# A change to a kernel

A Trainium2 kernel in raw Bass. Each change is traced through the code before it is run; then its result is given, and at the end why.

## The inputs

From the reference program:

~~~python
kernel_name = 'mk_gnn_preln_d2_gnn_r8_1e8d78'
~~~

The reference program's inputs, by name, type and shape:

~~~text
x: float32 [3750, 256]
src: int32 [120000]
dst: int32 [120000]
edge_type_8: int32 [120000]
L0_gnn_conv_weights: float32 [8, 4, 256, 64]
L0_gnn_attn_l: float32 [8, 4, 64]
L0_gnn_attn_r: float32 [8, 4, 64]
L0_gnn_h_bias: float32 [256]
L1_gnn_basis: float32 [4, 256, 256]
L1_gnn_comp: float32 [8, 4]
L1_gnn_loop_w: float32 [256, 256]
L1_gnn_h_bias: float32 [256]
L1_gnn_ln_gamma: float32 [256]
L1_gnn_ln_beta: float32 [256]
~~~

## The kernel

This version passes the check below. Parts that the changes do not touch are left out, as marked.

~~~python
from contextlib import ExitStack
import concourse.bass as bass
import numpy as np
from concourse import mybir
N, E, D, NREL, NH, HD = 3750, 120000, 256, 8, 4, 64
NB = 30
TAIL = N - (NB - 1) * 128
PAIRS = (E + NB * 255) // 256
CH = 2 * PAIRS
G = 32
KT = -(-CH // 128)
PAD = KT * 128 - CH
GROUPS = [(PAD, G - PAD)] + [(k, G) for k in range(G, KT * 128, G)]
SLOTS = E // 128 + NB
TWOS = (SLOTS - NB) // 2 * 2
GROUPS1 = [(k, min(G, SLOTS - k)) for k in range(0, SLOTS, G)]
UNITS = [(k, 2) for k in range(0, TWOS, 2)] + [(k, 1) for k in range(TWOS, SLOTS)]
ENT = 2 * NB + 1
BY_SP = [56 * j + 55 for j in range(17)]
BY_ACT = []
ER, EC = 125, 960
PARTS = (slice(0, 112), slice(112, ER))
EP = E + 128
ROW0 = D + NH
WIDE = NREL * (ROW0 + NH)
CW = 424
FAR = 1048576.0
NEG = -1e30
CUT = 1e31
BIG = float(2.0**100)
F32, I32, BF16, FR = mybir.dt.float32, mybir.dt.int32, mybir.dt.bfloat16, mybir.dt.float32r
UPPER = -4096
ND = 5
CUTS = 15
SIGNS = 21
TURN = 22
ALU = mybir.AluOpType
ACT = mybir.ActivationFunctionType
AX = mybir.AxisListType.X
VE, SE, SYE = mybir.EngineType.DVE, mybir.EngineType.Activation, mybir.EngineType.SP
def program(nc, x, src, dst, et, w0, al, ar, hb0, basis, comp, loopw, hb1, gam, bet, out):
    tab0 = nc.dram_tensor("tab0", [NB * 128 * NREL, ROW0], F32).ap()
    tab1 = nc.dram_tensor("tab1", [NB * 128 * NREL, D], F32).ap()
    w1d = [nc.dram_tensor(f"w1d{i}", [128, 2, 2304], F32).ap() for i in range(2)]
    sdst = nc.dram_tensor("sdst", [EP, 1], F32).ap()
    skey = nc.dram_tensor("skey", [EP, 1], F32).ap()
    okey = nc.dram_tensor("okey", [E], F32).ap()
    place = nc.dram_tensor("place", [N, 1], F32).ap()
    dlt = nc.dram_tensor("dlt", [KT * 128, 128], BF16).ap()
    typ = nc.dram_tensor("typ", [KT * 128, 128], BF16).ap()
    qd = nc.dram_tensor("qd", [KT * 128, 127], F32).ap()
    maskd = nc.dram_tensor("maskd", [6, KT, 4, 4, G], F32).ap()
    rtot = nc.dram_tensor("rtot", [ER], F32).ap()
    ctx = ExitStack()
    with ctx:
        def sb(name, shape, dt=F32):
            return ctx.enter_context(nc.sbuf_tensor(name, shape, dt))
        def sem(name):
            return ctx.enter_context(nc.semaphore(name))
        def over(name, shape, dt, at):
            return nc.alloc_sbuf_tensor_at(name, shape, dt, offset=at)[tuple(slice(None) for _ in shape)]
        X = sb("X", [128, NB, D])
        acc_at = nc.sbuf_base
        ACC = sb("ACC", [128, NB * ROW0])
        z_at = nc.sbuf_base
        Z = sb("Z", [128, 2 * G * ROW0])
        FE = Z[:, :].rearrange("p (s k f) -> p s k f", s=2, f=ROW0)
        STF = Z[:, 0:2 * NREL * ROW0].rearrange("p (s n) -> p s n", s=2)
        ST = [Z[:, a:a + 2 * NREL * ROW0].rearrange("p (s r f) -> p s r f", s=2, f=ROW0) for a in (0, G * ROW0)]
        z0 = 2 * NREL * ROW0
        W0 = Z[:, z0:z0 + 4096].rearrange("p (c n) -> p c n", c=2)
        BAS = Z[:, z0 + 4096:z0 + 6144].rearrange("p (c b o) -> p c b o", c=2, b=4)
        PRD = Z[:, z0 + 6144:z0 + 8192]
        oh_at = nc.sbuf_base
        OHZ = sb("OHZ", [128, 2 * G * 128])
        OH = OHZ[:, :].rearrange("p (s k d) -> p s k d", s=2, d=128)
        ERB = ACC[:, 6656:6656 + NB * 32]
        DLB = OHZ[:, G * 128:].bitcast(BF16).rearrange("p (s k e) -> p s k e", s=2, e=128)
        ALR = (OHZ[:, 4800:6848], Z[:, z0 + 4096:z0 + 6144])
        DN, SN, TN, KN, JN = (OHZ[0:ER, EC * i:EC * (i + 1)] for i in range(5))
        TK = OHZ[:, 4800:5824].rearrange("p (t e) -> p t e", e=128)
        TL = OHZ[:, 5824:6848].rearrange("p (t e) -> p t e", e=128)
        H = OHZ[:, 6848:7360].rearrange("p (s f) -> p s f", s=2)
        H1 = OHZ[:, 6144:6912].rearrange("p (s f) -> p s f", s=3)
        MR = OHZ[0:48, 7360:7872].rearrange("p (g h k) -> p g h k", g=4, h=4)
        er3_at = nc.sbuf_base
        ER3 = sb("ER3", [128, 3, NB * 32], BF16)
        idb = sb("idb", [128, 128], BF16)
        dl_at = nc.sbuf_base
        DL = sb("DL", [128, KT * 128], BF16)
        KI = sb("KI", [128, KT * 128], I32)
        td_at = nc.sbuf_base
        TD = sb("TD", [128, KT, 128])
        TY = TD[:, :, :].rearrange("p t e -> p (t e)").bitcast(BF16).rearrange("p (s c) -> p s c", s=2)
        iob = sb("iob", [128, 128])
        IDX = sb("IDX", [128, 130])
        before, ident, after = IDX[:, 0:128], IDX[:, 1:129], IDX[:, 2:130]
        ones = sb("ones", [128, 128])
        rows = sb("rows", [128, 4, D])
        cmp_ = sb("cmp", [128, 32])
        wel = sb("wel", [128, 2, 64])
        weh = sb("weh", [128, 2, 64], FR)
        wex = sb("wex", [128, 2, 64], FR)
        WH = (over("wh0", [128, 2, WIDE], FR, acc_at), over("wh1", [128, 2, 2048], FR, z_at + 4 * 4160))
        WX = (over("wx0", [128, 2, WIDE], FR, z_at + 4 * z0 + 32768), over("wx1", [128, 2, 2048], FR, z_at))
        WL = (over("wlh", [128, 2, 256], FR, td_at), over("wlx", [128, 2, 256], FR, td_at + 2048))
        HX = (over("hx0", [128, 2, 2, 256], FR, acc_at + 8 * WIDE), over("hx1", [128, 2, 2, 256], FR, z_at + 4 * 12480))
        HXA = over("hxa", [128, 2, ND, 256], FR, dl_at)
        ELB = sb("ELB", [128, ND, 32])
        MT = ACC[:, 5632:7680]
        st6 = sb("st6", [128, NB, 6])
        mv = sb("mv", [128, NB, 2])
        ve = sb("ve", [128, NB])
        sd = sb("sd", [128, NB])
        rs = sb("rs", [128, NB])
        nmr = sb("nmr", [128, NB])
        dn4 = sb("dn4", [128, 2, 4])
        rc4 = sb("rc4", [128, 2, 4])
        H0 = sb("H0", [128, 2, D])
        HM = (H0, OHZ[:, 5632:6144].rearrange("p (s f) -> p s f", s=2))
        sm = sb("sm", [128, 2, NB])
        io30 = sb("io30", [128, NB])
        kid = sb("kid", [128, KT])
        cnp = sb("cnp", [128, 32])
        stt = sb("stt", [128, NB + 1])
        nbf = sb("nbf", [128, NB])
        nbi = sb("nbi", [128, NB], I32)
        nch = sb("nch", [128, NB])
        inc = sb("inc", [128, NB])
        zer = sb("zer", [128, NB])
        bse = sb("bse", [128, NB])
        t830 = sb("t830", [128, KT, NB])
        bk = sb("bk", [128, KT])
        lo = sb("lo", [128, KT])
        off = sb("off", [128, KT])
        offi = sb("offi", [128, KT], I32)
        bkc = sb("bkc", [128, KT])
        bkt = sb("bkt", [KT, 128])
        b260 = sb("b260", [KT, 64], I32)
        b32 = sb("b32", [KT, 64], I32)
        erm_at = nc.sbuf_base
        ERM = sb("ERM", [128, 1024])
        HXL = over("hxl", [128, 2, 256], FR, erm_at + 2048)
        TLB = ERM[:, 0:512].bitcast(BF16).rearrange("p (t e) -> p t e", e=128)
        TYB = ERM[:, 512:1024].bitcast(BF16).rearrange("p (t e) -> p t e", e=128)
        LW = [ERM[:, 512 * i:512 * i + 512].rearrange("p (c o) -> p c o", c=2) for i in range(2)]
        erg_at = nc.sbuf_base
        ERG = sb("ERG", [128, G // 2, 96], BF16)
        TI = OHZ[:, 1920:2944].bitcast(I32).rearrange("p (t e) -> p t e", e=128)
        E61 = ERG[:, :, :].rearrange("p q r -> p (q r)").bitcast(F32)
        t61 = E61[:, 0:KT * ENT].rearrange("p (t e) -> p t e", e=ENT)
        end61, base61, blk61 = (E61[:, KT * ENT + ENT * i:KT * ENT + ENT * i + ENT] for i in range(3))
        off1 = sb("off1", [128, KT])
        offi1 = sb("offi1", [128, KT], I32)
        lo1 = sb("lo1", [128, KT])
        unit_at = bkt[:, :].bitcast(I32)
        TDF = TD[:, :, :].rearrange("p t e -> p (t e)")
        pid = sb("pid", [128, 2], I32)
        own = sb("own", [128, 2])
        key16 = sb("key16", [128, 16])
        pick = sb("pick", [128, 16])
        EV = sb("EV", [128, G * 4])
        E2 = sb("E2", [128, G * 4])
        QQ = sb("QQ", [128, 129])
        FW = sb("FW", [128, 128])
        BW = sb("BW", [128, 128])
        MX = sb("MX", [128, 128])
        ZR = sb("ZR", [128, 128])
        EX = sb("EX", [128, 128])
        PK = sb("PK", [128, 2])
        RV = sb("RV", [1, 2, 128])
        mk_at = nc.sbuf_base
        MK = sb("MK", [1, 6, 128])
        ROWKEY = over("rowkey", [128, KT * 128], I32, er3_at)
        QROWS = [over(f"qs{i}", [128, D], F32, erg_at + 1024 * i) for i in range(3)] + \
                [over(f"qa{i}", [128, D], F32, mk_at + 1024 * i) for i in range(3)]
        MA = sb("MA", [128, 6, KT])
        MB = sb("MB", [128, 4, KT])
        MC = sb("MC", [128, 2, KT])
        sf = sb("sf", [1, 128])
        tb = sb("tb", [1, 128])
        CF = sb("CF", [1, 2, 128])
        CC = sb("CC", [128, 2])
        g4 = sb("g4", [1, 8, 4])
        sp4 = sb("sp4", [1, 4])
        F4 = sb("F4", [128, 4])
        nxi = sb("nxi", [ER, 1], I32)
        nxt = sb("nxt", [ER, 1])
        vio = sb("vio", [1, 1])
        flag = sb("flag", [1, 1], I32)
        qi = ERM[0:ER, 0:256].bitcast(I32).rearrange("p (a q) -> p a q", a=2)
        qf_ = ERM[0:ER, 256:768].rearrange("p (a q) -> p a q", a=4)
        qc = sb("qc", [ER, 8])
        qn = sb("qn", [ER, 2], I32)
        qs = FW[0:ER, 0:60].rearrange("p (a n) -> p a n", a=2)
        PB = [ctx.enter_context(nc.psum_tensor(f"PB{i}", [128, 512], F32)) for i in range(8)]
        q_c, q_a = [sem(f"q_c{i}") for i in range(2)], [sem(f"q_a{i}") for i in range(2)]
        q_l, q_g, q_s, q_p = ([sem(f"q_{n}{i}") for i in range(2)] for n in "lgsp")
        q_0, q_1 = sem("q_0"), sem("q_1")
        def sort_if_needed(e):
            di, dr = qi[:, 1, 0:1], qi[:, 0, 0:ER]
            drf, eq, tree, lower = (qf_[:, i, :] for i in range(4))
            dcf, tot, rank, cnt, new, key, last, pos = (qc[:, i:i + 1] for i in range(8))
            def hold(s, to):
                e.wait_ge(s, to)
                e.sem_inc(q_1, 1)
            def chain(s, base):
                done = [0]
                def link(ins):
                    ins.then_inc(s, 1)
                    done[0] += 1
                    hold(s, base + done[0])
                return link, done
            def total(link, to):
                w = 64
                while w:
                    link(e.tensor_tensor(tree[:, 0:w], tree[:, 0:w], tree[:, w:2 * w], ALU.add))
                    w //= 2
                link(e.tensor_copy(to, tree[:, 0:1]))
            def piece(i, second):
# ... lines 221 to 291 left out
        s_m, s_w1p, s_er, s_dp, s_nx, s_mt, s_mr = (sem(f"s_{n}") for n in ("m", "w1p", "er", "dp", "nx", "mt", "mr"))
        s_tu, s_sc, s_ty, s_es, s_oh, s_pick, s_eg = (sem(f"s_{n}") for n in ("tu", "sc", "ty", "es", "oh", "pick", "eg"))
        s_e2, s_et, s_pk, s_row, s_rv, s_cf, s_cc = (sem(f"s_{n}") for n in ("e2", "et", "pk", "row", "rv", "cf", "cc"))
        s_z, s_fx, s_mx, s_zr, s_xr, s_wt, s_fm1, s_ff, s_ef = (
            sem(f"s_{n}") for n in ("z", "fx", "mx", "zr", "xr", "wt", "fm1", "ff", "ef"))
        s_sr, s_pair, s_add, s_acc, s_o1, s_ge, s_id, s_ap, s_pl = (
# ... lines 298 to 311 left out
        d_dlt, d_qd, d_mk = (sem(f"d_{n}") for n in ("dlt", "qd", "mk"))
        d_tab = [sem(f"d_tab{i}") for i in range(2)]
        d_gm, d_gq = sem("d_gm"), sem("d_gq")
        d_dlb = [sem(f"d_dlb{i}") for i in range(2)]
# ... lines 316 to 322 left out
        NG = len(GROUPS)
        full = (NB - 1) * 128
        XS = ((0, 2), (2, 6), (6, 14), (14, 22), (22, NB - 1))
        NORMS = [(0, 2), (2, 6)] + [(a, a + 3) for a in range(6, NB, 3)]
        NPAIR = CH // 2
        NUNIT = len(UNITS)
        FIN = 11
        def x_of(k):
            return next((i for i, (a, b) in enumerate(XS) if k < b), len(XS))
        def norm_of(b):
            return next(i for i, (a, c) in enumerate(NORMS) if b < c) + 1
        def hx_of(layer, b, i):
            return HXA[:, i, b, :] if layer == 0 and b < ND else HX[layer][:, i, b % 2, :]
        def product_no(layer, b, j):
            if layer == 0 and b < ND:
                return 4 * b + j + 1 if j < 4 else 4 * ND + b + 1
            return 5 * b + j + 1 if layer == 0 else 5 * NB + 4 * b + j + 1
        def last_product(layer, b):
            return product_no(layer, b, 4 if layer == 0 else 3)
        def h_of(layer, b):
            return H[:, b % 2, :] if layer == 0 else H1[:, b % 3, :]
        def reuses_hx(layer, b):
            return b > 1 and (layer == 1 or b >= ND + 2)
        def pair_no(g, q):
            return (GROUPS[g][0] - PAD) // 2 + q
        def units_before(k):
            return sum(a < k for a, n in UNITS)
        def units_of(g):
            k0, n = GROUPS1[g]
            return range(units_before(k0), units_before(k0 + n))
        def quarters(g):
            return -(-GROUPS[g][1] // 8)
        def batch_no(g, c):
            return sum(quarters(i) for i in range(g)) + c // 8
        def halves(g):
            return 2 if GROUPS[g][1] > 4 else 1
        def scored(g, half):
            return sum(halves(i) for i in range(g)) + half + 1
        def all_scored(g):
            return scored(g, halves(g) - 1)
        def mask_loads(g):
            return 1 if GROUPS[g][1] == G else 4
        def added_in_turn(g):
            return 0 if GROUPS[g][1] <= 8 else 9 if g == NG - 1 else 4
        def cuts(g):
            return (6, 10, 14) if g == NG - 1 else (5, 8, 11)
        def landed(layer, g, k):
            if layer == 0:
                return d_fe[g % 2][0], sum(16 * GROUPS[i][1] for i in range(g % 2, g + 1, 2))
            before = sum(16 * GROUPS[i][1] for i in range(g % 2, NG, 2)) if k == 0 else 0
            return d_fe[g % 2][k], before + sum(16 * (part(i, c) == k) for i in range(g % 2, g + 1, 2) for c in range(GROUPS1[i][1])
                                               if not direct(GROUPS1[i][0] + c))
        def part(g, c):
            return c // 4 if g == len(GROUPS1) - 1 else c // 8
        def direct(k):
            return k in BY_SP or k in BY_ACT
        def place_of(k):
            by = BY_SP if k in BY_SP else BY_ACT
            i = by.index(k)
            return 3 * (by is BY_ACT) + i % 3, i // 3
        def unit_of(k):
            return next(u for u, (a, n) in enumerate(UNITS) if a <= k < a + n)
        def rows_of(g, k):
            c = GROUPS1[g][0] + k
            return QROWS[place_of(c)[0]][:, :] if direct(c) else FE[:, g % 2, k, 0:D]
        def row_loads(e, engine, by, i, first, last):
            c = by[i]
            slot, use = place_of(c)
            if i >= 3:
                e.wait_ge(s_pair, NPAIR + unit_of(by[i - 3]) + 1)
            for p in range(first, last, 16):
                at = nc.values_load_multi_w_load_instructions(
                    ROWKEY[c % 128:c % 128 + 1, c // 128 * 128 + p:c // 128 * 128 + p + 16], engines=[engine],
                    min_val=0, max_val=NB * 128 * NREL - 1, skip_runtime_bounds_check_because=
                    "a key is 8 times a node plus a type, or one of the padding's below 30000")[1]
                for r, v in enumerate(at):
                    e.dma_start(QROWS[slot][p + r:p + r + 1, :], tab1[bass.ds(v, 1), :]).then_inc(d_q[slot], 16)
        def alone(b):
            return b % 5 in (0, 2)
        def so_far(b, kind):
            return sum(alone(k) == kind for k in range(b + 1))
        class Order:
            def __init__(self, own):
                self.own, self.count, self.past = own, {}, []
            def of(self, s=None):
                s = s or self.own
                self.count[s.num] = n = self.count.get(s.num, 0) + 1
                self.past = [(s, n), *self.past[:1]]
                return s, 1
            def last(self, k=1):
                return self.past[k - 1]
        def head_rows(n):
            return (lambda t: t.rearrange("p (h k) -> p h k", h=4),
                    lambda t: t.rearrange("p (h k) -> p h k", h=4)[:, :, 0],
                    lambda t: t.rearrange("p (h k) -> p h k", h=4)[:, :, n - 1])
# ... lines 418 to 420 left out
        def bank(p):
            return PB[rings[0][p % 4] if p < NPAIR else rings[1][(p - NPAIR) % 5]]
        def features(t, j):
            return t[:, 2 * ROW0 * j:2 * ROW0 * (j + 1)].rearrange("p (r f) -> p r f", f=ROW0)[:, :, 0:D]
        def two(t):
            return t.rearrange("p (r f) -> p r f", f=D)
        def heads(t):
            return t[:, :, 0:NREL * ROW0].rearrange("p c (r f) -> p c r f", f=ROW0)[:, :, :, D:ROW0]
        def stores(layer, b):
            return 16 * (NB // 2 * layer + b // 2 + 2 * layer * (b % 2))
        def by_chunk(t):
            return t.rearrange("(t p) -> p t", p=128)
# ... lines 433 to 435 left out
        def _(sp):
            def load_x(i):
                a, b = XS[i]
                sp.dma_start(X[:, a:b, :], x[a * 128:b * 128, :].rearrange("(b p) f -> p b f", p=128)).then_inc(d_x[i], 16)
# ... lines 440 to 470 left out
            for layer in range(2):
                to = (tab0, tab1)[layer].rearrange("(b p r) f -> b p r f", p=128, r=NREL)
                for b in range(NB):
# ... lines 474 to 486 left out
                    if b == NB - 1:
                        sp.wait_ge(s_e0, i + 1)
                        first, second = ((0, 3), (3, 6)) if layer == 0 else ((0, 4), (4, 6))
                        for k, rel in ((1, first), (3 - layer, second)):
                            sp.wait_ge(s_ev, 3 * i + k)
                            sp.dma_start(to[b][:, rel[0]:rel[1], :], ST[layer][:, b % 2, rel[0]:rel[1], 0:(ROW0, D)[layer]]
                                         ).then_inc(d_tab[b % 2], 16)
                        sp.wait_ge(s_ev, 3 * i + 3)
                        if layer == 0:
                            sp.wait_ge(s_tl, i + 1)
                        sp.dma_start(to[b][:, 6:8, :], ST[layer][:, b % 2, 6:8, 0:(ROW0, D)[layer]]).then_inc(d_tab[b % 2], 16)
                        continue
                    sp.wait_ge(s_ev, 3 * i + 3)
# ... lines 500 to 503 left out
                    width = D if layer == 1 or late else ROW0
                    sp.dma_start(to[b][:, :, 0:width], ST[layer][:, b % 2, :, 0:width]).then_inc(d_tab[b % 2], 16)
                    if layer == 0:
                        load_behind(b)
# ... lines 508 to 530 left out
                def load_targets(g):
                    k0, n = GROUPS[g]
                    sp.dma_start(DLB[:, g % 2, 0:n, :].rearrange("p k e -> p (k e)"),
                                 dlt[k0:k0 + n, :].rearrange("(o k) e -> o (k e)", o=1).to_broadcast([128, n * 128])
                                 ).then_inc(d_dlb[g % 2], 16)
                def load_types(g):
                    k0, n = GROUPS[g]
                    a = -(-n // 8)
                    sp.dma_start(TY[0:32 * a, g % 2, 0:128 * n // a],
                                 typ[k0:k0 + n, :].rearrange("(a k) e -> a (k e)", a=a).unsqueeze(1).to_broadcast([a, 32, 128 * n // a])
                                 ).then_inc(d_ty[g % 2], 16)
                def load_masks(g):
                    k0, n = GROUPS[g]
                    w = 4 // mask_loads(g)
                    for h in range(0, 4, w):
                        sp.dma_start(MK[:, :, n * h:n * h + n * w],
                                     maskd[:, k0 // 128, k0 % 128 // G, h:h + w, k0 % G:k0 % G + n].rearrange("(o i) h k -> o i (h k)", o=1)).then_inc(d_gm, 16)
                def load_steps(g):
                    k0, n = GROUPS[g]
                    sp.dma_start(QQ[0:4 * n, 1:128],
                                 qd[k0:k0 + n, :].unsqueeze(0).to_broadcast([4, n, 127])).then_inc(d_gq, 16)
# ... lines 552 to 562 left out
                for g in range(NG):
# ... lines 564 to 568 left out
                    if g + 2 < NG:
                        sp.wait_ge(s_sc, all_scored(g))
                        load_targets(g + 2)
                        sp.wait_ge(s_ty, all_scored(g))
                        load_types(g + 2)
                for c in range(2):
# ... lines 575 to 580 left out
            for i in range(2):
                sp.wait_ge(d_tab[i], 16 * (NB + 4 * i))
            sp.wait_ge(s_rk, 1)
            sp.wait_ge(s_sc, all_scored(NG - 1))
            for i in range(len(BY_SP)):
                row_loads(sp, SYE, BY_SP, i, 0, 128)
            for b in range(4, NB - 1, 5):
                sp.wait_ge(s_ap, so_far(b, True))
# ... lines 589 to 599 left out
        def _(pool):
# ... lines 601 to 682 left out
            for i in range(2):
                pool.wait_ge(d_tab[i], 16 * (NB // 2 + 2 * i))
                pool.wait_ge(d_w1[i], 32)
            for g in range(NG):
# ... lines 687 to 701 left out
            for i in range(2):
                pool.wait_ge(d_tab[i], 16 * (NB + 4 * i))
            pool.wait_ge(*o.last())
            for g in range(len(GROUPS1)):
# ... lines 706 to 711 left out
        def _(dv):
# ... lines 713 to 726 left out
            def norm_scale(a, b, no):
                dv.wait_ge(*o.last())
                dv.tensor_scalar(ve[:, a:b], mv[:, a:b, 1], 1e-5, None, ALU.add).then_inc(*o.of(s_ve))
                dv.wait_ge(s_sd, no)
                dv.reciprocal(rs[:, a:b], sd[:, a:b]).then_inc(*o.of())
                dv.wait_ge(*o.last())
                dv.scalar_tensor_tensor(nmr[:, a:b], mv[:, a:b, 0], -1.0, rs[:, a:b], ALU.mult,
                                        ALU.mult).then_inc(*o.of(s_nm))
            def first_stats(k):
                dv.wait_ge(d_x[x_of(k)], 16)
                dv.wait_ge(*o.last(2))
                dv.bn_stats(st6[:, k, :], X[:, k, :]).then_inc(*o.of())
                dv.wait_ge(*o.last())
                dv.bn_aggr(mv[:, k, :], st6[:, k, :]).then_inc(*o.of())
            def first_norm(i):
                a, b = NORMS[i]
                for k in range(a, b):
                    first_stats(k)
                norm_scale(a, b, i + 1)
            def split(raw, rest, tmp):
                dv.wait_ge(*o.last())
                dv.tensor_scalar(tmp.bitcast(I32), raw.bitcast(I32), UPPER, None, ALU.bitwise_and).then_inc(*o.of(s_wm))
                dv.wait_ge(*o.last())
                dv.tensor_tensor(rest, raw, tmp, ALU.subtract).then_inc(*o.of(s_wx))
            def flat(t):
                return t.rearrange("p c n -> p (c n)")
# ... lines 753 to 765 left out
            def fold(i):
                a, c, u = i // 4, i // 2 % 2, i % 2
                n, w = slice(1024 * u, 1024 * u + 1024), 32 * a + 16 * u
                dv.wait_ge(s_fm, i + 1)
                dv.wait_ge(*o.last(2))
                dv.tensor_reduce(wel[:, c, w:w + 16], PRD[:, n].rearrange("p (n d) -> p n d", d=HD), AX,
                                 ALU.add).then_inc(*o.of(s_fr))
            def first_columns(layer, b):
                s, i = b % 2, NB * layer + b
                dv.wait_ge(s_mm, product_no(layer, b, 0))
                if b > 1:
                    dv.wait_ge(d_tab[s], stores(layer, b))
                dv.wait_ge(*o.last(2))
                if layer == 0 and b >= ND:
# ... lines 780 to 782 left out
            def split_weights(c, half):
                raw = (PRD, W0[:, 0, :])[c][:, 1024 * half:1024 * half + 1024]
                up = (W0[:, 1, :], BAS[:, :, :, :].rearrange("p c b o -> p (c b o)"))[c][:, 1024 * half:1024 * half + 1024]
                dv.wait_ge(s_w1p, c + 1)
                dv.tensor_scalar(up.bitcast(I32), raw.bitcast(I32), UPPER, None, ALU.bitwise_and).then_inc(*o.of())
                dv.wait_ge(*o.last())
                dv.tensor_tensor(raw, raw, up, ALU.subtract).then_inc(*o.of(s_ws if half else None))
            def split_loop():
                raw, up = (t.rearrange("p c o -> p (c o)") for t in LW)
                dv.wait_ge(d_lw, 16)
                dv.wait_ge(*o.last(2))
                dv.tensor_scalar(up.bitcast(I32), raw.bitcast(I32), UPPER, None, ALU.bitwise_and).then_inc(*o.of())
                dv.wait_ge(*o.last())
                dv.tensor_tensor(raw, raw, up, ALU.subtract).then_inc(*o.of(s_lw))
            def units_first():
                def on(ins):
                    ins.then_inc(*o.of())
                    dv.wait_ge(*o.last())
                def over_chunks(t):
                    return t.unsqueeze(1).to_broadcast([128, KT, ENT])
# ... lines 803 to 916 left out
                def over_chunks(t):
                    return t[:, :].unsqueeze(1).to_broadcast([128, KT, NB])
# ... lines 919 to 1022 left out
            def weights(j):
                n = slice(512 * j, 512 * j + 512)
                dv.wait_ge(d_w[j], 16)
                for c in range(2):
                    i = 2 * j + c
                    if j > 1:
                        dv.wait_ge(s_wh, i - 3)
                    split(two(W0[:, c, n]), features(WX[0][:, c, :], j), two(MT[:, 512 * (i % 4):512 * (i % 4) + 512]))
# ... lines 1031 to 1086 left out
            def load_places(g):
                k0, n = GROUPS[g]
                at = nc.values_load_multi_w_load_instructions(
                    b260[k0 // 128:k0 // 128 + 1, k0 % 128 // 2:(k0 % 128 + n) // 2], engines=[VE],
                    min_val=0, max_val=(NB - 1) * ROW0, skip_runtime_bounds_check_because=
                    "the number of the block is clamped to NB - 1 on the chip")[1]
                for i, v in enumerate(at):
                    places[pair_no(g, i)] = v
# ... lines 1095 to 1103 left out
            def add(i, width, done):
                a = ACC[:, bass.ds(places[i], width)]
                previous = o.last()
                dv.wait_ge(s_pair, done + i + 1)
                dv.tensor_tensor(a, a, bank(done + i)[:, 0:width], ALU.add).wait_op(*previous, "sem-ge").then_inc(*o.of(s_add))
            def types(g):
                n = GROUPS[g][1]
                rows_, w = 32 * -(-n // 8), 64 * min(n, 8)
                dv.wait_ge(d_ty[g % 2], 16 * (g // 2 + 1))
                for i in range(0, 128 * min(n, 8), 512):
                    dv.wait_ge(s_sc, scored(g, i // 512))
                    dv.scalar_tensor_tensor(ERM[0:rows_, i:i + min(512, 2 * w - i)], TY[0:rows_, g % 2, i:i + min(512, 2 * w - i)], own[0:rows_, 1:2],
                                            PB[2 + i // 512][0:rows_, 0:min(512, 2 * w - i)], ALU.is_equal, ALU.mult).then_inc(*o.of(s_ty))
            def onehot0(g, c):
                k0, n = GROUPS[g]
                w = min(8, n - c)
                if g:
                    dv.wait_ge(s_pair, min(pair_no(g - 1, c // 2 + 4), pair_no(g, 0)))
                dv.tensor_tensor(OH[:, 0, c:c + w, :], DL[:, k0 + c:k0 + c + w].unsqueeze(2).to_broadcast([128, w, 128]),
                                 (iob[:, :] if c and g == NG - 1 else lanes).unsqueeze(1).to_broadcast([128, w, 128]), ALU.is_equal).then_inc(*o.of(s_oh))
            def scale_rows(g, c):
                s, n = g % 2, GROUPS[g][1]
                w = min(8, n - c)
                f = FE[:, s, c:c + w, 0:D].rearrange("p k (h d) -> p k h d", h=4)
                weights = PB[5][:, 256:256 + 4 * n].rearrange("p (h k) -> p k h", h=4)[:, c:c + w, :]
                dv.wait_ge(*o.last(2))
                dv.tensor_tensor(f, f, weights.unsqueeze(3).to_broadcast([128, w, 4, HD]),
                                 ALU.mult).then_inc(*o.of(s_sr))
            def attend(g):
# ... lines 1133 to 1164 left out
                L, B = RV[:, 0, 0:R], RV[:, 1, 0:R]
# ... lines 1166 to 1210 left out
                dv.tensor_copy(FE[:, s, 0:n, D:ROW0],
                               PB[5][:, 256:256 + R].rearrange("p (h k) -> p k h", h=4)).then_inc(*o.of(s_ef))
            def rescale(g):
                at = places[pair_no(g, 0)]
# ... lines 1215 to 1300 left out
            def onehot(g):
                k0, n = GROUPS1[g]
                if g >= 2:
                    dv.wait_ge(s_pair, NPAIR + units_before(k0 - G))
                dv.tensor_tensor(OH[:, g % 2, 0:n, :], DL[:, k0:k0 + n].unsqueeze(2).to_broadcast([128, n, 128]),
                                 lanes.unsqueeze(1).to_broadcast([128, n, 128]), ALU.is_equal).then_inc(*o.of(s_o1))
            dv.wait_ge(s_mm, 9 * NB)
            dv.wait_ge(s_hi, 2 * NB)
            dv.wait_ge(*o.last())
            dv.wait_ge(s_kt, KT + 4)
            dv.tensor_copy(lanes, iob[:, :]).then_inc(*o.of())
            dv.tensor_copy(shift, rows[:, 3, :]).then_inc(*o.of())
            dv.tensor_copy(gamma, rows[:, 2, :]).then_inc(*o.of())
            dv.wait_ge(*o.last())
            onehot(0)
            onehot(1)
            def own_rest(b):
                t, m = PB[4][:, 0:D], ERM[:, 256:512]
                dv.wait_ge(s_tr, 2 * NB + b + 1)
                dv.wait_ge(*o.last())
                dv.tensor_scalar(m.bitcast(I32), t.bitcast(I32), UPPER, None, ALU.bitwise_and).then_inc(*o.of(s_hm))
                dv.wait_ge(*o.last())
                dv.tensor_tensor(HXL[:, 1, :], t, m, ALU.subtract).then_inc(*o.of(s_lo))
            def own_product(b):
                a = ACC[:, ROW0 * b:ROW0 * b + D]
                dv.wait_ge(s_mm, 9 * NB + b + 1)
                dv.wait_ge(*o.last())
                dv.tensor_tensor(a, a, PB[4][:, D:2 * D], ALU.add).then_inc(*o.of(s_tl))
            for g in range(len(GROUPS1)):
                if g == NB:
                    own_product(g - 1)
                for n in (2, 1):
                    units = [u for u in units_of(g) if UNITS[u][1] == n]
                    for i in range(0, len(units), 16):
                        load_units(units[i:i + 16])
                        for u in units[i:i + 16]:
                            add(u, D, NPAIR)
                            if u - units_of(g)[0] == 3 and 0 < g < NB:
                                own_product(g - 1)
                            if u - units_of(g)[0] == 7 and g < NB:
                                own_rest(g)
                if g < NB:
                    dv.wait_ge(s_h, 2 * NB + g + 1)
                    dv.tensor_tensor(X[:, g, :], X[:, g, :], shift, ALU.add).then_inc(*o.of())
                if g + 2 < len(GROUPS1):
                    onehot(g + 2)
            def stats(first):
                for b in range(first, first + 10):
                    dv.wait_ge(s_ge, b + 1)
                    dv.wait_ge(*o.last(2))
                    dv.bn_stats(st6[:, b, :], ACC[:, ROW0 * b:ROW0 * b + D]).then_inc(*o.of())
                    dv.wait_ge(*o.last())
                    dv.bn_aggr(mv[:, b, :], st6[:, b, :]).then_inc(*o.of())
            stats(0)
            stats(10)
            dv.wait_ge(s_ge, NB)
            dv.wait_ge(*o.last())
            dv.tensor_scalar(mv[:, 20:NB, 0], sm[:, 0, 20:NB], 1.0 / D, None, ALU.mult).then_inc(*o.of())
            dv.tensor_scalar(sm[:, 1, 20:NB], sm[:, 0, 20:NB], -1.0 / D, None, ALU.mult).then_inc(*o.of(s_nmean))
            norm_scale(0, 10, FIN + NB)
            for first in range(0, NB, 10):
                if first == 0:
                    norm_scale(10, 20, FIN + NB + 1)
                blocks = range(first, first + 10)
                for b in (b for b in blocks if alone(b)):
                    i, a = so_far(b, True) - 1, ACC[:, ROW0 * b:ROW0 * b + D]
                    dv.wait_ge(*o.last(2))
                    dv.scalar_tensor_tensor(a, a, mv[:, b, 0:1], gamma, ALU.subtract, ALU.mult).then_inc(*o.of())
                    if i > 3:
                        dv.wait_ge(s_wt, NG + i - 3)
                    dv.wait_ge(*o.last(2))
                    dv.tensor_scalar(diag[i % 4][:, :], ident[:, :], rs[:, b:b + 1], None, ALU.mult).then_inc(*o.of(s_zr))
                for b in (b for b in blocks if not alone(b)):
                    a = ACC[:, ROW0 * b:ROW0 * b + D]
                    dv.wait_ge(s_id, so_far(b, False))
                    dv.tensor_tensor(a, a, gamma, ALU.mult).then_inc(*o.of(s_first))
                if first == 10:
                    dv.wait_ge(s_sq, 10)
                    dv.wait_ge(*o.last())
                    dv.tensor_scalar(mv[:, 20:NB, 1], mv[:, 20:NB, 1], 1.0 / D, None, ALU.mult).then_inc(*o.of())
                    norm_scale(20, NB, FIN + NB + 2)
        @block.scalar
        def _(ac):
            o = Order(o_act)
            def root(a, b, no):
                ac.wait_ge(s_ve, no)
                ac.activation(sd[:, a:b], ve[:, a:b], ACT.Sqrt).then_inc(*o.of(s_sd))
            def relu(layer, b):
                s, i = b % 2, NB * layer + b
                ac.wait_ge(s_nm, norm_of(b) if layer == 0 else FIN + b)
                if layer == 0 and b > 1:
                    ac.wait_ge(s_tr, i - 1)
                if layer == 1 and b > 2:
                    ac.wait_ge(s_tl, i - 2)
                ac.activation(h_of(layer, b), X[:, b, :], ACT.Relu, bias=nmr[:, b:b + 1],
                              scale=rs[:, b:b + 1]).then_inc(*o.of(s_h))
            def upper(layer, b):
                s, i = b % 2, NB * layer + b
                ac.wait_ge(s_hm, i + 1)
                if reuses_hx(layer, b):
                    ac.wait_ge(s_mm, last_product(layer, b - 2))
                ac.activation(hx_of(layer, b, 0), HM[layer][:, s, :], ACT.Copy).then_inc(*o.of(s_hi))
            def columns(layer, b, j):
                s, i = b % 2, NB * layer + b
                ac.wait_ge(s_mm, product_no(layer, b, j))
                if b > 1:
                    ac.wait_ge(d_tab[s], stores(layer, b))
                if layer == 0 and b >= ND:
                    ac.activation(STF[:, s, CW * j:CW * j + CW], PB[j][:, 0:CW], ACT.Copy).then_inc(*o.of(s_ev))
                else:
                    ac.activation(ST[layer][:, s, 2 * j:2 * j + 2, 0:D], PB[j][:, :].rearrange("p (r f) -> p r f", r=2),
                                  ACT.Copy).then_inc(*o.of(s_ev))
            root(0, 2, 1)
            for layer in range(2):
                for b in range(2):
                    if layer == 1:
                        root(b, b + 1, FIN + b)
                    relu(layer, b)
                    if layer == 1 and b == 0:
                        upper(layer, 0)
                for i in range(2 if layer == 1 else 0):
                    ac.wait_ge(s_pt, KT + i + 3)
                    ac.activation(TDF[:, 512 * i:512 * i + 512], PB[4 + i][:, :], ACT.Copy).then_inc(*o.of(s_kt))
                for j in range(4 if layer == 0 else 0):
                    n = slice(512 * j, 512 * j + 512)
                    for c in range(2):
                        i = 2 * j + c
                        ac.wait_ge(s_wm, i + 1)
                        ac.activation(features(WH[0][:, c, :], j), two(MT[:, 512 * (i % 4):512 * (i % 4) + 512]), ACT.Copy).then_inc(*o.of(s_wh))
                    if j in (0, 2):
                        upper(layer, j // 2)
                for b in range(NB):
                    columns(layer, b, 1)
                    if b + 1 < NB and (b or layer):
                        upper(layer, b + 1)
                    columns(layer, b, 2)
                    columns(layer, b, 3)
                    if layer == 0 and ND <= b < ND + 10:
                        if b == ND:
                            ac.wait_ge(s_fr, 8)
                            ac.wait_ge(s_key, 3)
                        for k in (1 + 2 * (b - ND), 2 + 2 * (b - ND)):
                            ac.wait_ge(*o.last(2))
                            ac.activation(OHZ[0:ER, 4800 + EC * (1 - k % 2):5760 + EC * (1 - k % 2)], JN, ACT.Sign, bias=inc[0:ER, k:k + 1], scale=-1.0,
                                          accum_out=cnp[0:ER, k:k + 1]).then_inc(*o.of(s_sg if k == SIGNS - 1 else None))
                    if layer == 0 and b == 0:
                        root(2, 6, 2)
                    if layer == 0 and b == ND - 1:
                        ac.wait_ge(s_wm, 9)
                        ac.activation(weh[:, :, :].rearrange("p c n -> p (c n)"), MT[:, 0:128], ACT.Copy).then_inc(*o.of(s_wh))
                        up = MT[:, 0:128].rearrange("p (c n) -> p c n", c=2)
                        ac.activation(heads(WH[0]), up[:, :, 0:32].rearrange("p c (r h) -> p c r h", h=4), ACT.Copy).then_inc(*o.of(s_wh))
                        ac.activation(WH[0][:, :, NREL * ROW0:WIDE], up[:, :, 32:64], ACT.Copy).then_inc(*o.of(s_wh))
                    if layer == 1 and b + 2 < NB:
                        root(b + 2, b + 3, FIN + b + 2)
                    if b + 2 < NB:
                        relu(layer, b + 2)
                    if layer == 0 and b >= 3 and b % 3 == 0 and b + 3 < NB:
                        root(b + 3, b + 6, 3 + (b - 3) // 3)
                if layer == 1:
                    break
                def turned(g):
                    d = DLB[:, g % 2, 0:GROUPS[g][1], :].rearrange("p k e -> p (k e)")
                    ac.wait_ge(d_dlb[g % 2], 16 * (g // 2 + 1))
                    ac.activation(d, d, ACT.Abs, bias=kid[:, 0:1], scale=-1.0).then_inc(*o.of())
                    ac.wait_ge(*o.last())
                    ac.activation(d, d, ACT.Relu, bias=ones[:, 0:1], scale=-1.0).then_inc(*o.of(s_tu))
                def stage(g):
                    k0, n = GROUPS[g]
                    at = nc.values_load_multi_w_load_instructions(
                        b32[k0 // 128:k0 // 128 + 1, k0 % 128 // 2:(k0 % 128 + n) // 2], engines=[SE],
                        min_val=0, max_val=(NB - 1) * 32, skip_runtime_bounds_check_because=
                        "the number of the block is clamped to NB - 1 on the chip")[1]
                    if g:
                        ac.wait_ge(s_sc, all_scored(g - 1))
                    for q in range(n // 2):
                        ac.activation(ERG[:, q, :].rearrange("p (i r) -> p i r", i=3), ER3[:, :, bass.ds(at[q], 32)],
                                      ACT.Copy).then_inc(*o.of(s_eg if q == n // 2 - 1 else None))
                turned(0)
                ac.wait_ge(s_er, 1)
                ac.wait_ge(s_blk, 1)
                stage(0)
                for g in range(NG):
                    k0, n = GROUPS[g]
                    R = 4 * n
                    if g + 1 < NG:
                        turned(g + 1)
                        stage(g + 1)
                    ac.wait_ge(s_z, g + 1)
                    ac.activation(fe, fz, ACT.Exp).then_inc(*o.of(s_fx))
                    ac.wait_ge(s_zr, g + 1)
                    ac.activation(EX[0:R, :], ZR[0:R, :], ACT.Exp).then_inc(*o.of(s_xr))
                ac.activation(sm[:, 0, 0:1], ones[:, 0:1], ACT.Sqrt).then_inc(*o.of())
                ac.wait_ge(s_oh, batch_no(NG - 1, G))
                for i in range(2):
                    ac.wait_ge(s_pt, KT + i + 1)
                    ac.activation(DL[:, 512 * i:512 * i + 512], PB[2 + i][:, :], ACT.Copy).then_inc(*o.of(s_kt))
            def own_rows(b):
                if b:
                    ac.wait_ge(s_tr, 2 * NB + b)
                ac.activation(ERM[:, 0:256], X[:, b, :], ACT.Relu, bias=nmr[:, b:b + 1], scale=rs[:, b:b + 1]).then_inc(*o.of(s_h))
            ac.wait_ge(s_pt, KT + 4)
            ac.wait_ge(s_rk, 1)
            own_rows(0)
            for b in range(NB):
                ac.wait_ge(s_hm, 2 * NB + b + 1)
                if b:
                    ac.wait_ge(s_mm, 9 * NB + b)
                ac.activation(HXL[:, 0, :], ERM[:, 256:512], ACT.Copy).then_inc(*o.of(s_hi))
                if b + 1 < NB:
                    own_rows(b + 1)
            ac.activation(sm[:, 0, 0:1], ones[:, 0:1], ACT.Gelu).then_inc(*o.of())
            ac.wait_ge(s_tl, 3 * NB)
            ac.wait_ge(s_add, NPAIR + NUNIT)
            for b in range(NB):
                a = ACC[:, ROW0 * b:ROW0 * b + D]
                if b < 20:
                    ac.activation(a, a, ACT.Gelu).then_inc(*o.of(s_ge))
                else:
                    ac.activation(a, a, ACT.Gelu, accum_out=sm[:, 0, b:b + 1]).then_inc(*o.of(s_ge))
            def scaled(first):
                ac.wait_ge(s_nm, FIN + NB + first // 10)
                for b in range(first, first + 10):
                    a = ACC[:, ROW0 * b:ROW0 * b + D]
                    if not alone(b):
                        ac.activation(a, a, ACT.Identity, bias=nmr[:, b:b + 1], scale=rs[:, b:b + 1]).then_inc(*o.of(s_id))
            def taken(first):
                for b in range(first, first + 10):
                    if alone(b):
                        i = so_far(b, True) - 1
                        ac.wait_ge(s_wt, NG + i + 1)
                        ac.activation(X[:, b, :], PB[1 + i % 4][:, 0:D], ACT.Copy).then_inc(*o.of(s_ap))
            root(0, 10, FIN + NB)
            root(10, 20, FIN + NB + 1)
            scaled(0)
            ac.wait_ge(s_nmean, 1)
            for b in range(20, NB):
                if b >= 22:
                    ac.wait_ge(s_sq, b - 21)
                ac.activation(H0[:, b % 2, :], ACC[:, ROW0 * b:ROW0 * b + D], ACT.Square, bias=sm[:, 1, b:b + 1],
                              accum_out=mv[:, b, 1:2]).then_inc(*o.of(s_sq))
            taken(0)
            scaled(10)
            taken(10)
            root(20, NB, FIN + NB + 2)
            scaled(20)
            taken(20)
        @block.tensor
        def _(pe):
            def flip(layer, b):
                s, i = b % 2, NB * layer + b
                pe.wait_ge(s_h, i + 1)
                if b > 1:
                    pe.wait_ge(s_lo, i - 1)
                pe.transpose(PB[6 + s][:, 0:128], h_of(layer, b)[:, 0:128], ident[:, :])
                pe.transpose(PB[6 + s][:, 128:256], h_of(layer, b)[:, 128:256], ident[:, :]).then_inc(s_tr, 1)
            def product(upper, lower, to, parts):
                for i, hx in enumerate((upper, lower)):
                    for c in range(2):
                        for u in range(2 - i):
                            last = pe.matmul(to, hx[:, 128 * c:128 * c + 128], parts[u](c),
                                             start=(i == 0 and c == 0 and u == 0), stop=(i == 1 and c == 1))
                last.then_inc(s_mm, 1)
            def columns(layer, b, j):
                i = NB * layer + b
                if b == 0 and layer == 0:
                    pe.wait_ge(s_wh, 2 * j + 2)
                    pe.wait_ge(s_wx, 2 * j + 2)
                if b == 0 and layer == 1 and j > 1:
                    pe.wait_ge(s_kt, KT + j - 1)
                if b == 0 and layer == 1 and j == 0:
                    pe.wait_ge(d_wj[0], 16)
                    pe.wait_ge(d_wj[1], 16)
                if b == ND and layer == 0 and j == 0:
                    pe.wait_ge(s_wh, 11)
                    pe.wait_ge(s_wx, 11)
                if j == 0:
                    pe.wait_ge(s_hi, i + 1)
                    pe.wait_ge(s_lo, i + 1)
                if b and j == 0:
                    pe.wait_ge(s_e0, i)
                elif j == 4:
                    pe.wait_ge(s_tl, b)
                elif b:
                    pe.wait_ge(s_ev, 3 * (i - 1) + j)
                both = WH[layer], WX[layer]
                if layer == 1:
                    n, parts = 512, [lambda c, w=w: w[:, c, 512 * j:512 * j + 512] for w in both]
                elif b < ND:
                    n, parts = 512, [lambda c, w=w: features(w[:, c, :], j) for w in both]
                else:
                    n = min(CW, WIDE - CW * j)
                    parts = [lambda c, w=w: w[:, c, CW * j:CW * j + n] for w in both]
                product(hx_of(layer, b, 0), hx_of(layer, b, 1), PB[j][:, 0:n], parts)
            def rest(b):
                if b == 0:
                    pe.wait_ge(s_wh, 9)
                    pe.wait_ge(s_wx, 9)
                else:
                    pe.wait_ge(s_tl, b - 1)
                product(hx_of(0, b, 0), hx_of(0, b, 1), PB[4 + b % 2][:, 0:64], [lambda c, w=w: w[:, c, :] for w in (weh, wex)])
            pair = 0
            def weigh(g, k, n, width, slot):
                nonlocal pair
                if 4 <= pair < NPAIR:
                    pe.wait_ge(s_add, pair - 3)
                if pair >= NPAIR + 5:
                    pe.wait_ge(s_add, pair - 4)
                p = bank(pair)[:, 0:width]
                for i in range(n):
                    rows_ = rows_of(g, k + i) if width == D else FE[:, g % 2, k + i, 0:width]
                    last = pe.matmul(p, OH[:, slot, k + i, :], rows_, start=(i == 0), stop=(i == n - 1))
                last.then_inc(s_pair, 1)
                pair += 1
            pe.wait_ge(s_const, 1)
            flip(0, 0)
            for b in range(NB):
                columns(0, b, 0)
                columns(0, b, 1)
                if b + 1 < NB:
                    flip(0, b + 1)
                columns(0, b, 2)
                columns(0, b, 3)
                if b >= ND:
                    columns(0, b, 4)
                elif b == ND - 1:
                    for k in range(ND):
                        rest(k)
                if b == CUTS:
                    pe.wait_ge(s_cn, 1)
                    pe.wait_ge(s_sg, 1)
                    pe.matmul(PB[5][:, 256:288], ones[0:ER, :], cnp[0:ER, 0:32], start=True, stop=True).then_inc(s_cs, 1)
                if b in (CUTS + 2, CUTS + 5):
                    i = (b - CUTS) // 5
                    pe.wait_ge(s_bkc, i + 1)
                    pe.transpose(PB[5][0:KT, 256 + 128 * i:384 + 128 * i], bkc[:, :], ident[:, :]).then_inc(s_bt, 1)
                if 0 <= b - TURN < KT:
                    t = b - TURN
                    pe.wait_ge(s_loc, 1)
                    pe.wait_ge(d_off, 16 * 2 * KT)
                    if t:
                        pe.wait_ge(s_kt, t)
                    else:
                        pe.wait_ge(s_blk, 1)
                    pe.transpose(PB[5][:, 256:384], TL[:, t, :], ident[:, :])
                    pe.transpose(PB[5][:, 384:512], TK[:, t, :], ident[:, :]).then_inc(s_pt, 1)
            def scores(g, half):
                k0, n = GROUPS[g]
                if half == 0:
                    pe.wait_ge(s_eg, g + 1)
                    if g == 0:
                        pe.wait_ge(s_ev, 3 * NB)
                        pe.wait_ge(s_tl, NB)
                for m in (2 * half, 2 * half + 1):
                    for a in range(-(-n // 8)):
                        q = 4 * a + m
                        if q >= n // 2:
                            continue
                        for i in range(3):
                            last = pe.matmul(PB[2 + half][32 * a:32 * a + 32, 256 * (m % 2):256 * (m % 2) + 256],
                                             ERG[:, q, 32 * i:32 * i + 32],
                                             DLB[:, g % 2, 2 * q:2 * q + 2, :].rearrange("p k e -> p (k e)"),
                                             start=(i == 0), stop=(i == 2))
                last.then_inc(s_sc, 1)
            def select(g):
                n = GROUPS[g][1]
                parts = -(-n // 8)
                pe.wait_ge(s_ty, all_scored(g))
                if g == 0:
                    pe.wait_ge(s_pick, 1)
                for j in range(min(n, 8)):
                    to = PB[4][:, 128:256].rearrange("p (a k h) -> p a k h", a=4, h=4)[:, 0:parts, j, :]
                    last = pe.matmul(to, ERM[0:32 * parts, 128 * j:128 * j + 128],
                                     pick[0:32 * parts, 0:4 * parts].rearrange("p (a h) -> p a h", h=4), start=True, stop=True)
                last.then_inc(s_es, 1)
            def late(g, a, b):
                for q in range(a, min(b, GROUPS[g][1] // 2)) if g >= 0 else ():
                    if q % 4 == 0:
                        pe.wait_ge(s_oh if q else s_sr, batch_no(g, 2 * q) + 1)
                        if q and g == NG - 1:
                            pe.wait_ge(s_sr, batch_no(g, 2 * q) + 1)
                    weigh(g, 2 * q, 2, ROW0, 0)
            pe.wait_ge(s_minus, 1)
            pe.wait_ge(s_const, 2)
            pe.wait_ge(s_m, 1)
            dl, co, no, none = MB[:, 1, :], MA[:, 4, :], MK[0:1, 0, 0:KT], MK[0:1, 1, 0:KT]
            pe.matmul(PB[5][:, 256:256 + KT], before, dl, start=True, stop=False)
            pe.matmul(PB[5][:, 257:256 + KT], MX[:, :], dl[:, 0:KT - 1], start=False, stop=False)
            pe.matmul(PB[5][:, 256:256 + KT], ident[0:1, :], no, start=False, stop=True).then_inc(s_dp, 1)
            pe.wait_ge(s_m, 3)
            pe.matmul(PB[5][:, 264:264 + KT], after, co, start=True, stop=False)
            pe.matmul(PB[5][:, 264:263 + KT], ZR[:, :], co[:, 1:KT], start=False, stop=False)
            pe.matmul(PB[5][:, 264:264 + KT], ident[0:1, :], none, start=False, stop=True).then_inc(s_nx, 1)
            pe.wait_ge(s_m, 4)
            pe.transpose(PB[5][0:48, 384:512], MA[:, :, :].rearrange("p i t -> p (i t)"), ident[:, :]).then_inc(s_mt, 1)
            for half in range(halves(0)):
                scores(0, half)
            select(0)
            pe.wait_ge(s_acc, 1)
            for g in range(NG):
                k0, n = GROUPS[g]
                R = 4 * n
                pe.wait_ge(s_e2, g + 1)
                pe.transpose(PB[4][0:R, 0:128], E2[:, 0:R], ident[:, :]).then_inc(s_et, 1)
                late(g - 1, 4, cuts(g)[0])
                pe.wait_ge(s_pk, g + 1)
                pe.transpose(PB[5][0:1, 0:R], PK[0:R, 0:1], ident[0:R, 0:R])
                pe.transpose(PB[5][0:1, 128:128 + R], PK[0:R, 1:2], ident[0:R, 0:R]).then_inc(s_row, 1)
                late(g - 1, *cuts(g)[0:2])
                pe.wait_ge(s_cf, g + 1)
                pe.matmul(PB[4][0:R, 256:257], CF[:, 0, 0:R], ones[0:1, 0:1], start=True, stop=True)
                pe.matmul(PB[4][0:R, 257:258], CF[:, 1, 0:R], ones[0:1, 0:1], start=True, stop=True).then_inc(s_cc, 1)
# ... lines 1713 to 1743 left out
            def own_flip(b):
                pe.wait_ge(s_h, 2 * NB + b + 1)
                pe.wait_ge(s_tl, 2 * NB + b)
                pe.transpose(PB[4][:, 0:128], ERM[:, 0:128], ident[:, :])
                pe.transpose(PB[4][:, 128:256], ERM[:, 128:256], ident[:, :]).then_inc(s_tr, 1)
            def own_product(b):
                if b == 0:
                    pe.wait_ge(d_wj[2], 16)
                    pe.wait_ge(d_wj[3], 16)
                pe.wait_ge(s_hi, 2 * NB + b + 1)
                pe.wait_ge(s_lo, 2 * NB + b + 1)
                product(HXL[:, 0, :], HXL[:, 1, :], PB[4][:, D:2 * D], [lambda c, w=w: w[:, c, :] for w in WL])
# ... lines 1756 to 1778 left out
_INS = ['x', 'src', 'dst', 'edge_type_8', 'L0_gnn_conv_weights', 'L0_gnn_attn_l', 'L0_gnn_attn_r', 'L0_gnn_h_bias',
        'L1_gnn_basis', 'L1_gnn_comp', 'L1_gnn_loop_w', 'L1_gnn_h_bias', 'L1_gnn_ln_gamma', 'L1_gnn_ln_beta']
def kernel(**inputs):
# ... lines 1782 to 1785 left out
    for name in _INS:
# ... lines 1787 to 1791 left out
        args.append(nc.dram_tensor(f"in_{name}", a.shape, mybir.dt.from_np(a.dtype), kind="ExternalInput").ap())
    o = nc.dram_tensor("out_0", (N, D), F32, kind="ExternalOutput").ap()
# ... lines 1794 to 1797 left out
~~~

## The check

Each version is built for the chip and then run in the instruction-level simulator with its race detector on. The run must end, and the outputs must be finite and agree with the reference within bounds. A version can fail by a data race, a semaphore race, a deadlock, NaN or inf, wrong values, a read of memory that it has not written, or a refusal by the build. The simulator fills memory that was never written with NaN and refuses most reads of bytes that still belong to an earlier tile.

## Change 1, to the kernel above

~~~diff
--- before.py
+++ after.py
@@ -17,7 +17,7 @@
 UNITS = [(k, 2) for k in range(0, TWOS, 2)] + [(k, 1) for k in range(TWOS, SLOTS)]
 ENT = 2 * NB + 1
 BY_SP = [56 * j + 55 for j in range(17)]
-BY_ACT = []
+BY_ACT = [64 * j + 31 for j in range(15)]
 ER, EC = 125, 960
 PARTS = (slice(0, 112), slice(112, ER))
 EP = E + 128
@@ -1502,6 +1502,11 @@
             ac.wait_ge(s_pt, KT + 4)
             ac.wait_ge(s_rk, 1)
             own_rows(0)
+            for i in range(2):
+                ac.wait_ge(d_tab[i], 16 * (NB + 4 * i))
+            ac.wait_ge(s_sc, all_scored(NG - 1))
+            ac.wait_ge(s_ef, NG)
+            row_loads(ac, SE, BY_ACT, 0, 0, 128)
             for b in range(NB):
                 ac.wait_ge(s_hm, 2 * NB + b + 1)
                 if b:
@@ -1509,6 +1514,8 @@
                 ac.activation(HXL[:, 0, :], ERM[:, 256:512], ACT.Copy).then_inc(*o.of(s_hi))
                 if b + 1 < NB:
                     own_rows(b + 1)
+                if b + 2 < NB:
+                    row_loads(ac, SE, BY_ACT, (b + 2) // 2, b % 2 * 64, b % 2 * 64 + 64)
             ac.activation(sm[:, 0, 0:1], ones[:, 0:1], ACT.Gelu).then_inc(*o.of())
             ac.wait_ge(s_tl, 3 * NB)
             ac.wait_ge(s_add, NPAIR + NUNIT)
~~~

### Trace

1. Diff, in order.
   - Hunk 1: `BY_ACT` goes from empty to 64j+31, j = 0..14: 31, 95, 159, 223, 287, 351, 415, 479, 543, 607, 671, 735, 799, 863, 927. It feeds `direct`, `place_of`, `rows_of` and `landed`.
   - Hunk 2: on ScalarE after `own_rows(0)`, waits on `d_tab`, `s_sc` and `s_ef`, then `row_loads(ac, SE, BY_ACT, 0, 0, 128)`.
   - Hunk 3: in the b loop, half loads of index (b+2)//2, touching `QROWS` and `d_q`.

2. Range. SLOTS = 120000//128 + 30 = 967, so chunk 927 exists. The last call is b = 27, index 29//2 = 14, the last of 15. Index 1 is loaded at b = 0 and 1, index 2 at b = 2 and 3. Each index gets rows 0..63 and then 64..127. Coverage closes.

3. Memory of the new slots. `qa0..2` start at `mk_at` and take 1024 bytes each, 3072 in all. `MK` is [1, 6, 128] F32, also 3072 bytes, so `MA` is not touched. Could `MK` still be in use? The new `ac.wait_ge(s_ef, NG)` follows the final group's copy of the weights in `attend`. The body of `attend` is partly left out, but that copy closes the last group's score work, so no fault shows here. `ROWKEY` is read after `s_rk`, the same gate SP uses, and `tab1` after both `d_tab` waits.

4. Are the two lists disjoint? Equality needs 64j+31 = 56i+55, so 8j = 7i+3. j = 3, i = 3 gives 24 = 24, which is chunk 223. j = 10, i = 11 gives 80 = 80, which is chunk 671. Both chunks sit in both lists.

5. What `place_of(223)` returns: `by = BY_SP if k in BY_SP else BY_ACT` takes BY_SP, i = 3, so slot 0, use 1. ScalarE's call for its index 3 computes `slot, use = place_of(c)` with c = 223 and so addresses `QROWS[0]` and `d_q[0]`, SP's buffer and SP's semaphore, not `qa0` and `d_q[3]`.

6. Is the second writer ordered against the first? SP's index 3 waits `s_pair` for unit_of(55)+1 and writes rows 0..127 of `QROWS[0]`. ScalarE's index 3 waits for unit_of(31)+1 and writes the same rows at b = 4 and 5. Against chunk 55's read it is ordered: b = 4 comes after `s_hm` of `own_rest(4)`, which VectorE issues in group 4 after adding group 1's units. Against SP's writes of chunk 223 nothing is ordered: SP never waits on ScalarE here, and ScalarE waits on no `d_q`. Chunk 223 is the last of group 6 (192..223), so PE's read cannot stand between the two fills: the pair adds that let ScalarE reach b = 4 stop at group 4. Both sets of DMAs can be in flight on one row. The Trainium skill's DMA page says that two DMAs are not ordered by queue or engine and that only a completion semaphore orders them. The bytes are equal, but the two writes are unordered on every schedule.

7. Semaphore. `d_q[0]` now gets 2048 from SP and 2048 from ScalarE for use 1. PE's wait lines are left out. If the wait asks 2048 per use, 4096 can be met by a mixture of the two fills, and PE may read rows still being written. That follows the write overlap of step 6.

8. Later trips. Slot 3 should receive indices 0, 3, 6, 9, 12, but index 3 went to slot 0. Chunk 415 is index 6, so `place_of` gives use 2. With 2048 per use a wait would ask 6144 of `d_q[3]`, while 4096 has been posted. Index 9 waits for chunk 415's unit to finish, so the run would then stop. This lies in group 12, well after the b = 4 writes, and depends on an unseen wait.

9. Neighbours. The half loads sit after `own_rows(b + 1)`, so each activation precedes its DMAs. For index 4 at b = 6, the wait is for chunk 95, group 2, which is already added. No earlier stall shows. For indices 0 to 2 the slots 3, 4 and 5 have no other writer.

10. Ranking. First met is the unordered double write of `QROWS[0]` for chunk 223, at ScalarE's b = 4. It needs no unseen line. The ambiguous `d_q[0]` count comes second, at PE's group 6, and the likely stop at chunk 415 third. The forecast is a data race.

Verdict before the run: it fails with a data race (chance of passing: 3 in 100).

### Result

The version failed with a data race.

~~~text
RaceCondition: Single-core race (core 0)
WRITE(qs0_60) without proper synchronization with prior op WRITE(qs0_60) that updates d_q0 to 2064, but this WRITE only waited on d_q0 >= 2048. Both are SDMA packets (numbered per (queue, engine) ring, over the whole run, in the order their producers registered them): prior is packets on HWDGE queue of Activation (qActDynamicHW) engines 0 (#384 on engine 0); current is packets on HWDGE queue of SP (qSPDynamicHW) engines 0 (#627 on engine 0): different DMA queues, and nothing but a waited semaphore orders packets across queues. Remedy: wait the earlier DMA's semaphore before issuing the later o [cut]
Prior Instruction I-44057 : ACT DMACopy out=[dt.float32@qs0_60_set:[[256, 1], [1, 256]], R64[Activation_bcreg0_lo:Activation_bcreg0_hi]] in=[dt.float32@tab1_set:R[Activation_tmp_44055][[256, 1], [1, 256]], R64[Activation_bcreg0_lo:Activation_bcreg0_hi]] queue=qActDynamicHW mode=Copy oob_is_err=True cce_op=AluOpType.bypass single_packet=False ant_dge_precooked=True  update:S[d_q0]+=16
Current Instruction I-3389 :  SP DMACopy out=[dt.float32@qs0_60_set:[[256, 1], [1, 256]], R64[SP_bcreg0_lo:SP_bcreg0_hi]] in=[dt.float32@tab1_set:R[SP_tmp_3387][[256, 1], [1, 256]], R64[SP_bcreg0_lo:SP_bcreg0_hi]] queue=qSPDynamicHW mode=Copy oob_is_err=True cce_op=AluOpType.bypass single_packet=False ant_dge_precooked=True  update:S[d_q0]+=16
~~~

## Trying a fix

Steps 4 to 6 found it: chunk 223 is in both lists. `qs0_60` is `QROWS[0]`; the prior write, ScalarE's, takes `d_q0` to 2064, one row past chunk 55's 2048, which is all the current SP write waited for. `BY_ACT` needs chunks outside `BY_SP`.

~~~diff
--- before.py
+++ after.py
@@ -18,5 +18,5 @@
 ENT = 2 * NB + 1
 BY_SP = [56 * j + 55 for j in range(17)]
-BY_ACT = [64 * j + 31 for j in range(15)]
+BY_ACT = [64 * j + 29 for j in range(15)]
 ER, EC = 125, 960
 PARTS = (slice(0, 112), slice(112, ER))
~~~

`BY_SP` is always 7 modulo 8 and the new list 5, so chunks 223 and 671 are no longer shared, and no pair holds two direct chunks. Each index stays in group 2j, after the trips b = 2j-2 and 2j-1 that load it, so the lead holds. Slots 3 to 5 now turn over in order, which also clears step 8's stall. The risk is unseen: PE's waits on `d_q`, Pool's skipping of direct chunks, and the last use of `MK`. Chance of passing: 85 in 100.

The patched version passed the check.

The run bears out the disjoint list; it was not run on a chip. The patch cures the fault: ScalarE now fills slots 3 to 5 on their own semaphores, and all 15 loads stay, with no order added. `place_of` still tests `BY_SP` first, so a later overlapping list would bring the fault back. "Each index stays in group 2j, after the trips" that load it fails for index 0, loaded before the b loop.

## Why change 1 failed

Two DMAs that fill one buffer, from one queue or from two, are not ordered by their queue or engine; a wait on the first one's completion semaphore orders them, and it may be reached through another engine's wait; the Trainium skill's DMA page gives the rule. Before the change `BY_ACT` was empty, so SP alone filled the row slots and its `s_pair` waits spaced the refills. On a chip the two fills carry equal bytes; the harm is in the surplus on `d_q[0]` and the missing fill on `d_q[3]`, so later waits likely pass early or never. PE's waits are left out, and this was not run.

The trace in hindsight. The forecast was right. Steps 4 to 6 decided it: the shared chunk, the redirection to SP's slot, and the missing order between the two fills. In step 6, "PE's read cannot stand between the two fills" is too strong. That read does not order the fills, but `own_rows(6)` comes before ScalarE's second half load at b = 5, and no printed line holds PE's read of chunk 223 back until that half has landed. Step 10 places the double write at ScalarE's b = 4; in the report ScalarE's write is the prior one, and SP's fill is the one that tripped the check.

Step 3 leans on the partly unseen `attend` for the end of `MK`'s use; the patched version, which loads the same slots behind the same waits, passed. Steps 7 and 8 assume a PE wait of 2048 per use, which is left out; neither the mixed count nor the stop at chunk 415 was run.

Step 4 found 671 but did not follow it: there SP's slot is 11 % 3 = 2, use 3, a second double fill.

To carry over. When work is split between two queues by index lists and a lookup tests one list first, solve for common members: a shared member sends both queues to one buffer and one semaphore.
